# A change to a kernel

A Trainium2 kernel in raw Bass. Each change is traced through the code before it is run; then its result is given, and at the end why.

## The inputs

From the reference program:

~~~python
kernel_name = 'mk_xattn_ffn_d2_seqx_r8_7a8386'
~~~

The reference program's inputs, by name, type and shape:

~~~text
x: float32 [8, 128, 128]
ctx_768: float32 [8, 128, 96]
L0_xattn_Wq: float32 [128, 512]
L0_xattn_Wk: float32 [96, 512]
L0_xattn_Wv: float32 [96, 512]
L0_xattn_Wo: float32 [512, 128]
L0_xattn_bo: float32 [128]
L0_ffn_Wg: float32 [128, 8]
L0_ffn_W1: float32 [8, 128, 256]
L0_ffn_W2: float32 [8, 128, 256]
L0_ffn_W3: float32 [8, 256, 128]
L1_xattn_Wq: float32 [128, 128]
L1_xattn_bq: float32 [128]
L1_xattn_Wk: float32 [96, 128]
L1_xattn_bk: float32 [128]
L1_xattn_Wv: float32 [96, 128]
L1_xattn_bv: float32 [128]
L1_xattn_Wo: float32 [128, 128]
L1_xattn_bo: float32 [128]
L1_ffn_k0: bool [256, 512]
L1_ffn_k1: bool [512, 512]
L1_ffn_k2: bool [512, 128]
L1_ffn_s0: float32 []
L1_ffn_s1: float32 []
L1_ffn_s2: float32 []
~~~

## The kernel

This version passes the check below. Parts that the changes do not touch are left out, as marked.

~~~python
from contextlib import ExitStack
import concourse.bass as bass
from concourse import mybir
F32 = mybir.dt.float32
F32R = mybir.dt.float32r
I32 = mybir.dt.int32
U32 = mybir.dt.uint32
U8 = mybir.dt.uint8
ALU = mybir.AluOpType
ACT = mybir.ActivationFunctionType
X = mybir.AxisListType.X
P = 128
NB = 8
NP = NB // 2
TG = 512
NT = NB * P // TG
C = 128
CK = 96
CK1 = CK + 1
H0, D0 = 8, 64
I0 = H0 * D0
NC0 = I0 // P
E = 8
HID = 256
NH = HID // P
H1, D1 = 16, 8
NG = 4
NS = 4
VW = 32
F1, F2 = 512, 512
EPS = 1e-5
RSQRT_SEED = 0x5F3759DF
def f32(ap):
    return ap.bitcast(F32)
def program(nc, a, out):
    with ExitStack() as ctx:
        def sb(name, shape, dt=F32):
            return ctx.enter_context(nc.sbuf_tensor(name, shape, dt))
        def sem(name):
            return ctx.enter_context(nc.semaphore(name))
        x_sb = sb("x_sb", [P, NB, C])
        ctx_sb = sb("ctx_sb", [P, NB, CK])
        ident = sb("ident", [P, P])
# ... lines 44 to 76 left out
        sums = sb("sums", [P, 2, H0])
        rsum = sb("rsum", [P, 2, H0])
        o_both = qo[:, 1].rearrange("p a (k n) -> p a k n", k=2)
        v_st, oT = o_both[:, 0], o_both[:, 1]
# ... lines 81 to 101 left out
        wv1 = sb("wv1", [CK1, C])
        wo1 = sb("wo1", [C, C])
        bo1 = sb("bo1", [P, C])
        bq1 = sb("bq1", [2, C])
        bq1_r = sb("bq1_r", [2, C], F32R)
        bq1_p = sb("bq1_p", [2, C])
        bq1_s = sb("bq1_s", [P, NS * C], F32R)
        ones_r = sb("ones_r", [P, TG], F32R)
        row_i = sb("row_i", [P, 1], I32)
        bit_i = sb("bit_i", [P, 3], I32)
        is_lo = sb("is_lo", [P, 3])
        sign = sb("sign", [P, 3])
        part = sb("part", [P, 2, TG], F32R)
        k_st = sb("k_st", [P, NG, NB * P], F32R)
        h_a = sb("h_a", [P, 2, NG, TG], F32R)
        ov = sb("ov", [P, NG * P])
        rsum1 = sb("rsum1", [P, H1])
        o1 = sb("o1", [P, C])
        o1T = sb("o1T", [P, C])
        k0_i = sb("k0_i", [P, 2, F1 // 4], I32)
        k1_i = sb("k1_i", [P, F1 // P, F2 // 4], I32)
        k2_i = sb("k2_i", [P, F2 // P, C // 4], I32)
        k0_u, k1_u, k2_u = (k[:, :, :].bitcast(U8) for k in (k0_i, k1_i, k2_i))
        d0_w = sb("d0_w", [P, F1], F32R)
        d1_w = sb("d1_w", [P, F1 // P, F2], F32R)
        d2_w = sb("d2_w", [P, F2 // P, C], F32R)
        scale = sb("scale", [P, 3])
        scale2 = sb("scale2", [P, 3])
        h_c = sb("h_c", [P, 2, F1 // P, TG], F32R)
        uT = kT0[:, 0:2, :].rearrange("p t (c n) -> p t c n", c=NH)
        silu = kT0[:, 2, :].rearrange("p (c n) -> p c n", c=NH)
        relu = kT0[:, :, :].rearrange("p t (c n) -> p (t c) n", c=2)
        lgT = ctxT[0:E, :]
        v1 = kT0[:, 3, :].rearrange("p (b c) -> p b c", c=C)
        v_a = qo[:, :, :, :].rearrange("p z a (b h d) -> p (z a b) h d", h=H1, d=VW)
        wk1_hi, wk1_lo = h_c[0:CK1, 0, 0, :], h_c[0:CK1, 0, 1, :]
        wv0_hi, wv0_lo = h_a[0:CK, 0, 2, :], h_a[0:CK, 0, 3, :]
# ... lines 139 to 141 left out
        q_sh = h_a[:, 0, 0:2, :]
        p1T = probsT[:, :, :, :].rearrange("p a (r g) q -> p a r g q", r=2)
        h_b = k_st[:, :, :].rearrange("p (s g) (u n) -> p s (g u) n", s=2, u=2)
        D_ORDER = ([(0, 0, m) for m in range(4)] + [(1, 0, 0), (1, 0, 1), (1, 0, 2), (0, 1, 0), (0, 1, 1), (0, 1, 2),
# ... lines 146 to 149 left out
        ps = ctx.enter_context(nc.psum_tensor("ps", [P, 8, 512], F32))
        D_POOL = (0, 2, 8)
        D_VECTOR_FIRST = (1, 3)
        D_BANK = (1, 0, 2, 3, 4, 5)
        ND = len(D_BANK)
        D_PARTS = ((0, slice(0, TG)), (1, slice(0, TG // 2)), (1, slice(TG // 2, TG)))
        Y_BANK = (D_BANK[16 % ND], D_BANK[17 % ND], D_BANK[18 % ND])
        Y_TURN = (6, 7, 0)
        def lo_count(n):
            return sum((m in D_POOL) == (n in D_POOL) for m in range(n + 1))
        M0 = 6
        NK1 = 16 * NG * 3
        LN_BANK = ((M0, M0), (4, M0 + 1), (3, M0 + 1), (0, M0 + 1))
        S_BANK, E_BANK, W_BANK = 0, 2, 4
        def v0_bank(b):
            return 4 + b % 2 if b < NB - 1 else M0 + 1
        def s_bank(b, a):
            return E_BANK if (b, a) == (0, 1) else S_BANK
        def score_row(a, r):
            return 2 * (1 - a) + r
        def q_bank(n):
            return n if n < NG else 5 + 2 * (n % 2)
        def t_bank(b):
            return 5 if b < NB - 1 else M0
        def o_cols(b):
            return (W_BANK, 0) if b < NB - 1 else (M0, P)
        ld_k0, ld_v0, ld_q0, ld_w0, ld_w1, ld_d = (sem("ld_" + n) for n in ("k0", "v0", "q0", "w0", "w1", "d"))
        ld_x = [sem("ld_x0"), sem("ld_x1")]
        ld_ctx = [sem("ld_ctx0"), sem("ld_ctx1")]
# ... lines 179 to 197 left out
        k1_ps, k1_h, k1_l, k1_fill, k1_st, v1_ps, v1_ok = (
            sem(n) for n in ("k1_ps", "k1_h", "k1_l", "k1_fill", "k1_st", "v1_ps", "v1_ok"))
        c_q_ps, c_part, c_q, c_v, c_s, c_max, c_w, c_qa, c_st, c_exp, c_o, c_ov, c_ovT, c_rs, c_norm, \
            c_oT_ps, c_oT, c_wo, c_x = (
                sem("c_" + n) for n in ("q_ps", "part", "q", "v", "s", "max", "w", "qa", "st", "exp", "o",
                                        "ov", "ovT", "rs", "norm", "oT_ps", "oT", "wo", "x"))
        d_w, d_ps, d_relu_a, d_relu_v, d_yT, d_hi, d_lo, d_lo_p, d_y, d_yT_ps, d_x = (
            sem("d_" + n) for n in ("w", "ps", "relu_a", "relu_v", "yT", "hi", "lo", "lo_p", "y", "yT_ps", "x"))
        A = a
        def stacked(ap):
            return ap[:, :].rearrange("c (h d p) -> c h p d", p=NS, d=D1)
        def repeated(ap):
            return ap[:, :].rearrange("c (h d) -> c h d", d=D1).unsqueeze(2).to_broadcast([ap.shape[0], H1, NS, D1])
        def row(ap, n):
            return ap.rearrange("(o c) -> o c", o=1).to_broadcast([n, ap.shape[0]])
        block = ctx.enter_context(nc.Block())
        @block.sync
        def _(sp):
            def load_half(dst, src, t, done):
                sp.dma_start(dst[:, 4 * t:4 * t + 4, :], src[4 * t:4 * t + 4].rearrange("b t c -> t b c")).then_inc(done[t], 16)
            sp.dma_start(wk0, A["L0_xattn_Wk"]).then_inc(ld_k0, 16)
            for t in range(NT):
                load_half(ctx_sb, A["ctx_768"], t, ld_ctx)
            sp.dma_start(wv0[:, :], A["L0_xattn_Wv"]).then_inc(ld_v0, 16)
            load_half(x_sb, A["x"], 0, ld_x)
            sp.dma_start(wq0, A["L0_xattn_Wq"]).then_inc(ld_q0, 16)
            load_half(x_sb, A["x"], 1, ld_x)
            for dst, src in ((wo0[:, :, :], A["L0_xattn_Wo"].rearrange("(k p) c -> p k c", p=P)),
                             (bo0[:, :], row(A["L0_xattn_bo"], P)), (wg[:, :], A["L0_ffn_Wg"])):
                sp.dma_start(dst, src).then_inc(ld_w0, 16)
            for dst, src in ((wq1[:, :], A["L1_xattn_Wq"]), (wk1[0:CK, :], A["L1_xattn_Wk"]),
                             (wk1[CK:CK1, :], row(A["L1_xattn_bk"], 1)), (wv1[0:CK, :], A["L1_xattn_Wv"]),
                             (wv1[CK:CK1, :], row(A["L1_xattn_bv"], 1)), (bq1[:, :], row(A["L1_xattn_bq"], 2)),
                             (wo1[:, :], A["L1_xattn_Wo"]), (bo1[:, :], row(A["L1_xattn_bo"], P))):
                sp.dma_start(dst, src).then_inc(ld_w1, 16)
            for dst, src in ((k0_i[:, :, :], A["L1_ffn_k0"].rearrange("(k p) c -> p k c", p=P)),
                             (k1_i[:, :, :], A["L1_ffn_k1"].rearrange("(k p) c -> p k c", p=P)),
                             (k2_i[:, :, :], A["L1_ffn_k2"].rearrange("(k p) c -> p k c", p=P)),
                             (scale[:, 0:1], row(A["L1_ffn_s0"], P)), (scale[:, 1:2], row(A["L1_ffn_s1"], P)),
                             (scale[:, 2:3], row(A["L1_ffn_s2"], P))):
                sp.dma_start(dst, src).then_inc(ld_d, 16)
            def load_up(e, buf):
                sp.dma_start(w12[:, buf, 0:HID], A["L0_ffn_W1"][bass.ds(e, 1)].rearrange("o p h -> p (o h)")).then_inc(ld_up[buf], 16)
                sp.dma_start(w12[:, buf, HID:2 * HID], A["L0_ffn_W2"][bass.ds(e, 1)].rearrange("o p h -> p (o h)")).then_inc(ld_up[buf], 16)
            def load_down(e, buf):
                sp.dma_start(w3[:, buf, :, :], A["L0_ffn_W3"][bass.ds(e, 1)].rearrange("o (k p) c -> p (o k) c", p=P)).then_inc(ld_down[buf], 16)
            sp.wait_ge(split_w0, 3)
            for buf in range(2):
                load_up(buf, buf)
# ... lines 247 to 266 left out
        def _(pool):
            step = [0]
            def chain(ins):
                step[0] += 1
                ins.then_inc(pool_step, 1)
                pool.wait_ge(pool_step, step[0])
            def ln_root(s, t):
                pool.wait_ge(ln_seed, s + 1)
                bs = slice(4 * t, 4 * t + 4)
                v, y, h, z = ve[:, bs], rs[:, bs], nt[:, bs], nu[:, bs]
                chain(pool.tensor_tensor(h, y, y, ALU.mult))
                chain(pool.tensor_tensor(h, h, v, ALU.mult))
                chain(pool.tensor_scalar(z, h, -10.0 / 3, None, ALU.add))
                chain(pool.tensor_tensor(z, z, h, ALU.mult))
                chain(pool.tensor_scalar(z, z, 5.0, None, ALU.add))
                chain(pool.tensor_tensor(y, z, y, ALU.mult))
                chain(pool.tensor_tensor(h, y, y, ALU.mult))
                chain(pool.tensor_tensor(h, h, v, ALU.mult))
                chain(pool.tensor_scalar(h, h, -0.5 * 0.375 ** 3, 1.5 * 0.375, ALU.mult, ALU.add))
                pool.tensor_tensor(y, h, y, ALU.mult).then_inc(ln_rs, 1)
            def ln_scale(s, t):
                pool.wait_ge(ln_rs, s + 1)
                for b in range(4 * t, 4 * t + 4):
                    pool.tensor_scalar(xn[:, b, :], x_sb[:, b, :], meanvar[:, b, 0:1], rs[:, b:b + 1],
                                       ALU.subtract, ALU.mult).then_inc(ln_xn, 1)
            pool.memset(f32(ones[:, :]), 1.0).then_inc(const_ok, 1)
            chain(pool.memset(ident[:, :], 0.0))
            chain(pool.memset(zero[:, :], 0.0))
            pool.affine_select(out=ident[:, :], in_=ident[:, :], compare_op=ALU.not_equal, fill=1.0, base=0,
                               pattern=[[-1, P]], channel_multiplier=1).then_inc(const_ok, 1)
            pool.wait_ge(const_ok, 2)
            chain(pool.iota(iota_e[:, :, :], [[0, NB], [1, E]], base=0, channel_multiplier=0,
                            allow_small_or_imprecise_dtypes=True))
            pool.iota(row_i[:, :], [[0, 1]], base=0, channel_multiplier=1).then_inc(const_ok, 1)
            for loaded, w, hi, lo in ((ld_k0, wk0, wk0_hi[0:CK, :], wk0_lo[0:CK, :]), (ld_v0, wv0[:, :], wv0_hi, wv0_lo),
                                      (ld_q0, wq0, wq0_hi[:, :], wq0_lo[:, :])):
                pool.wait_ge(loaded, 16)
                chain(pool.tensor_copy(hi, w))
                pool.tensor_tensor(lo, w, f32(hi), ALU.subtract).then_inc(split_w0, 1)
            def split_repeated(w, hi, lo):
                chain(pool.tensor_copy(stacked(hi), repeated(w)))
                chain(pool.tensor_tensor(stacked(lo), repeated(w), stacked(f32(hi)), ALU.subtract))
                chain(pool.memset(stacked(f32(hi))[:, :, NS - 1, :], 0.0))
                pool.memset(stacked(f32(lo))[:, :, NS - 1, :], 0.0).then_inc(split_w1, 1)
            pool.wait_ge(ln_xn, 4)
            pool.wait_ge(ld_w1, 16 * 8)
            pool.wait_ge(split_w0, 3)
            chain(pool.tensor_copy(wk1_hi[:, 0:C], wk1[:, :]))
            pool.tensor_tensor(wk1_lo[:, 0:C], wk1[:, :], f32(wk1_hi[:, 0:C]), ALU.subtract).then_inc(split_w1, 1)
            pool.wait_ge(split_w1, 1)
            pool.memset(f32(ones_r[:, :]), 1.0).then_inc(split_w1, 1)
            pool.memset(f32(bq1_s[:, :]), 0.0).then_inc(split_w1, 1)
            pool.wait_ge(split_w1, 3)
            pool.wait_ge(ld_x[1], 16)
            ln_root(0, 1)
            ln_scale(0, 1)
            pool.wait_ge(ld_w0, 16 * 3)
            pool.wait_ge(a_norm, 2)
            for b in range(NB):
                pool.wait_ge(ln_xn, b + 1)
                pool.tensor_tensor(x_sb[:, b, :], x_sb[:, b, :], bo0[:, :], ALU.add).then_inc(xb0, 1)
            pool.wait_ge(xb0, NB)
            chain(pool.memset(ctxT[CK:CK1, :], 1.0))
            chain(pool.memset(f32(ctxT_hi[CK:CK1, :]), 1.0))
            pool.memset(f32(ctxT_lo[CK:CK1, :]), 0.0).then_inc(const_ok, 1)
            pool.wait_ge(const_ok, 4)
            def split_expert(e, buf):
                pool.wait_ge(ld_up[buf], (e - buf) * 16 + 32)
                if not isinstance(e, int) or e >= 2:
                    pool.wait_ge(b_g, e * 4 - 4)
                pool.tensor_tensor(w12_hi[:, buf, :], w12[:, buf, :], zero[:, :].to_broadcast([P, 2 * HID]),
                                   ALU.add).then_inc(b_hi, 1)
                pool.wait_ge(b_hi, e + 1)
                pool.tensor_tensor(w12_lo[:, buf, :], w12[:, buf, :], f32(w12_hi[:, buf, :]), ALU.subtract).then_inc(b_lo, 1)
# ... lines 341 to 344 left out
            ln_root(1, 0)
            pool.wait_ge(a_wo, NB)
            for buf in range(2):
                split_expert(2 + buf, buf)
            pool.wait_ge(masks, 6)
            pool.tensor_copy(k_st[:, :, :].rearrange("p g n -> p (g n)"),
                             is_lo[:, 1:2].to_broadcast([P, NG * NB * P])).then_inc(k1_fill, 1)
            pool.wait_ge(ld_d, 16 * 6)
            pool.tensor_scalar(d1_w[:, :, :], k1_u[:, :, :], 2.0, -1.0, ALU.mult, ALU.add).then_inc(d_w, 1)
            pool.tensor_scalar(d2_w[:, :, :], k2_u[:, :, :], 2.0, -1.0, ALU.mult, ALU.add).then_inc(d_w, 1)
            with pool.Fori(2, E // 2) as i:
                for buf in range(2):
                    split_expert(i * 2 + buf, buf)
            pool.memset(top_w, 0.0).then_inc(zeros_ok, 1)
            chain(pool.memset(qo[:, :, :, :], 0.0))
            chain(pool.memset(v_a[:, :, :, D1:D1 + 1], 1.0))
            pool.wait_ge(v1_ok, NT)
            pool.tensor_copy(v_a[:, :, :, 0:D1], v1.rearrange("p b (h d) -> p b h d", d=D1)).then_inc(c_v, 1)
            for b in range(NB):
                if b == 4:
                    ln_root(2, 1)
                    pool.wait_ge(ln_rs, 3)
                    chain(pool.tensor_tensor(nm[:, 4:NB], meanvar[:, 4:NB, 0], rs[:, 4:NB], ALU.mult))
                    pool.tensor_scalar(nm[:, 4:NB], nm[:, 4:NB], -1.0, None, ALU.mult).then_inc(ln_nm, 1)
                pool.wait_ge(ln_xn, 2 * NB + b + 1)
                pool.tensor_tensor(x_sb[:, b, :], x_sb[:, b, :], bo1[:, :], ALU.add).then_inc(xb1, 1)
            for n in D_POOL:
                layer, t, m = D_ORDER[n]
                pool.wait_ge(d_hi, n + 1)
                pool.wait_ge(d_relu_a, n // 2 + 1)
                h = h_at[layer, t]
                pool.tensor_tensor(h[:, 1, m, :], relu[:, n % ND, :], f32(h[:, 0, m, :]), ALU.subtract).then_inc(d_lo_p, 1)
        @block.tensor
        def _(pe):
            def keep_clock(n, bank):
                for _ in range(2 * n):
                    pe.matmul(ps[:, bank, 0:P], ones[:, 0:1].to_broadcast([P, P]), ones[:, :], start=True, stop=True)
            def keep_busy(n, bank):
                for _ in range(n):
                    pe.matmul(ps[:, bank, :], ones[:, :], ones_r[:, :], start=True, stop=True)
            def split3(dst, w_hi, w_lo, x_hi, x_lo, start=True, stop=True):
                pe.matmul(dst, w_hi, x_hi, start=start, stop=False)
                pe.matmul(dst, w_hi, x_lo, start=False, stop=False)
                return pe.matmul(dst, w_lo, x_hi, start=False, stop=stop)
            def ln_transposes(s, t):
                for k in range(4):
                    pe.wait_ge(ln_xn, NB * s + 4 * t + k + 1)
                    ins = pe.transpose(ps[:, LN_BANK[s][t], k * P:(k + 1) * P], xn[:, 4 * t + k, :], ident[:, :])
                ins.then_inc(ln_ps, 1)
            pe.wait_ge(const_ok, 1)
            keep_clock(8, 7)
            pe.wait_ge(const_ok, 2)
            for b in range(NB):
                if b % 4 == 0:
                    pe.wait_ge(ld_ctx[b // 4], 16)
                ins = pe.transpose(ps[0:CK, b // 4, (b % 4) * P:(b % 4 + 1) * P], ctx_sb[:, b, :], ident[:, :])
                if b % 4 == 3:
                    ins.then_inc(ctxT_ps, 1)
                if b == 3:
                    keep_clock(3, 7)
            def k0_keys(t, k, bank):
                sl = slice(t * TG, (t + 1) * TG)
                split3(ps[:, bank, :], wk0_hi[0:CK, k * P:(k + 1) * P], wk0_lo[0:CK, k * P:(k + 1) * P],
                       ctxT_hi[0:CK, sl], ctxT_lo[0:CK, sl]).then_inc(k0_ps, 1)
            def v0_values(b):
                sl = slice(b * P, (b + 1) * P)
                if b >= 2:
                    pe.wait_ge(v0_ok_a, b - 1)
                split3(ps[:, v0_bank(b), :], ctxT_hi[0:CK, sl], ctxT_lo[0:CK, sl], wv0_hi, wv0_lo).then_inc(v0_ps, 1)
# ... lines 414 to 427 left out
            def a_queries(p):
                for m in range(2):
                    for k in (2 * m, 2 * m + 1):
                        ins = split3(ps[:, M0 + m, (k % 2) * 2 * P:(k % 2 + 1) * 2 * P],
                                     wq0_hi[:, k * P:(k + 1) * P], wq0_lo[:, k * P:(k + 1) * P],
                                     xT_hi[:, bass.ds(p * 2 * P, 2 * P)], xT_lo[:, bass.ds(p * 2 * P, 2 * P)])
                    ins.then_inc(a_q_ps, 1)
            def a_scores(p, j):
                for h in range(H0):
                    if j == 0 and h % 4 == 0:
                        pe.wait_ge(a_qe if h == 0 else a_qo, p + 1)
                    rows, k = slice(h % 2 * D0, (h % 2 + 1) * D0), h // 2
                    b = p * 2 + j
                    ins = pe.matmul(ps[:, 2 * j + h % 2, k * P:(k + 1) * P], q0[rows, k, j * P:(j + 1) * P],
                                    kT0[rows, k, b * P:(b + 1) * P], start=True, stop=True)
                ins.then_inc(a_s, 1)
            def a_probs_turn(p, j):
                pe.wait_ge(a_norm, p * 2 + j + 1)
                if j == 1:
                    pe.wait_ge(a_pt_a, p * 3 + 2)
                elif isinstance(p, int) and p == 0:
                    pe.wait_ge(k0_ok_v, 4)
                for h in range(H0):
                    ins = pe.transpose(ps[:, 4 + h // 4, (h % 4) * P:(h % 4 + 1) * P], probs[:, j, h, :], ident[:, :])
                ins.then_inc(a_pt_ps, 1)
            def a_values(p, j):
                for h in range(H0):
                    if j == 1 and h == 0:
                        pe.wait_ge(a_pt_v, p + 1)
                    elif h % 4 == 0:
                        pe.wait_ge(a_pt_a, p * 3 + (2 * j + h // 4 + 1 - j))
                    rows = slice(h % 2 * D0, (h % 2 + 1) * D0)
                    ins = pe.matmul(ps[rows, M0 + j, (h // 2) * P:(h // 2 + 1) * P], v0[:, p * 2 + j, h * D0:(h + 1) * D0],
                                    probsT[:, j, h, :], start=True, stop=True)
                ins.then_inc(a_o, 1)
            def a_out(p, j, last):
                bank = (M0 if last else 4) + j
                pe.wait_ge(a_oT_a if j == 0 else a_oT_v, p + 1)
                for k in range(NC0):
                    ins = pe.matmul(ps[:, bank, 0:C], oT[:, j, k * P:(k + 1) * P], wo0[:, k, :],
                                    start=(k == 0), stop=(k == NC0 - 1))
                ins.then_inc(a_wo, 1)
            def a_step(p, first, last):
# ... lines 471 to 473 left out
                        keep_clock(4, 4)
                        a_probs_turn(p, 0)
                        pe.wait_ge(k0_ok_a, 3)
                        pe.wait_ge(k0_ok_v, 5)
                        a_queries(p + 1)
                        keep_clock(6, 0)
                    else:
                        a_queries(p + 1)
                        pe.wait_ge(a_x, p * 2)
                        a_probs_turn(p, 0)
                    a_scores(p + 1, 0)
                else:
                    pe.wait_ge(a_x, p * 2)
                    a_probs_turn(p, 0)
                    pe.wait_ge(const_ok, 4)
                    pe.wait_ge(ld_w1, 16 * 8)
                    for t in range(NT):
                        for b in range(4):
                            bs = (4 * t + b) * P
                            ins = pe.matmul(ps[:, t, b * C:(b + 1) * C], ctxT[:, bs:bs + P], wv1[:, :],
                                            start=True, stop=True)
                        ins.then_inc(v1_ps, 1)
                a_probs_turn(p, 1)
                a_values(p, 0)
                if not last:
                    a_scores(p + 1, 1)
                a_values(p, 1)
                if last:
                    ln_transposes(1, 0)
                if first:
                    pe.wait_ge(a_oT_a, 1)
# ... lines 505 to 520 left out
            k0_keys(1, 3, 5)
            k0_keys(1, 0, M0)
            pe.wait_ge(v0_ok_v, 1)
            k0_keys(1, 1, M0 + 1)
            a_step(0, True, False)
            pe.wait_ge(ln_lo, NT)
            pe.wait_ge(ln_hi, NT)
            for p in range(1, NP - 1):
                a_step(p, False, False)
            a_step(NP - 1, False, True)
            def k1_keys(t):
                sl = slice(t * TG, (t + 1) * TG)
                split3(ps[:, M0 + t, :], wk1_hi[:, 0:C], wk1_lo[:, 0:C], ctxT_hi[:, sl], ctxT_lo[:, sl]).then_inc(k1_ps, 1)
            pe.wait_ge(masks, 10)
            def gate_logits(t):
                split3(ps[0:E, 5 - t, :], wg_hi[:, :], wg_lo[:, :],
                       xT_hi[:, t * TG:(t + 1) * TG], xT_lo[:, t * TG:(t + 1) * TG]).then_inc(g_T, 1)
# ... lines 538 to 547 left out
            def b_down(q, slot, buf, i):
                pe.wait_ge(ld_down[buf], i * 16 + 16)
                pe.wait_ge(b_u, q * NH + NH)
                for k in range(4):
                    for c in range(NH):
                        ins = pe.matmul(ps[:, 4 + slot, k * C:(k + 1) * C], uT[:, slot, c, k * P:(k + 1) * P],
                                        w3[:, buf, c, :], start=(c == 0), stop=(c == NH - 1))
                ins.then_inc(b_y, 1)
# ... lines 556 to 601 left out
            def c_queries(n):
# ... lines 603 to 609 left out
                split3(ps[:, bank, :], wq1_hi[:, gs], wq1_lo[:, gs], xT_hi[:, sl], xT_lo[:, sl], stop=False)
                pe.matmul(ps[:, bank, :], bq1_s[:, gs], ones_r[:, :], start=False, stop=True).then_inc(c_q_ps, 1)
            def c_score(b, a, g, r):
                row = score_row(a, r)
                rows, bs = slice(32 * row, 32 * row + 32), slice(b * P, (b + 1) * P)
                return pe.matmul(ps[:, s_bank(b, a) + r, g * P:(g + 1) * P], q_all[rows, g, bs], k_st[rows, g, bs],
                                 start=True, stop=True, tile_position=(32 * row, 0))
            def c_shift_one(b, a, g, r):
                row = 2 * a + r
                rows = slice(32 * row, 32 * row + 32)
                return pe.matmul(ps[:, E_BANK + r, g * P:(g + 1) * P], k_st[rows, g, b * P:(b + 1) * P],
                                 q_sh[rows, b % 2, g * P:(g + 1) * P], start=True, stop=True, tile_position=(32 * row, 0))
            def c_scores(b, a):
                if b > 0:
                    pe.wait_ge(c_max, 1 if (b, a) == (1, 0) else 2 * b + a)
                for g in range(NG):
                    if b == 0 and a == 0 and g != 1:
                        pe.wait_ge(c_q, max(g + 1, 2))
                    for r in range(2):
                        ins = c_score(b, a, g, r)
                ins.then_inc(c_s, 1)
            def c_shifted(b, a):
                if a == 0:
                    pe.wait_ge(c_qa, b + 1)
                if 2 * b + a > 0:
                    pe.wait_ge(c_exp, 2 * b + a)
                for g in range(NG):
                    for r in range(2):
                        ins = c_shift_one(b, a, g, r)
                ins.then_inc(c_st, 1)
# ... lines 640 to 650 left out
                shifted.then_inc(c_st, 1)
                scores.then_inc(c_s, 1)
            def c_turn_max(b):
                pe.wait_ge(c_max, 2 * b + 2)
                if b >= 1:
                    pe.wait_ge(c_qa, b)
                if b >= 4:
                    pe.wait_ge(c_x, b - 3)
                for g in range(NG):
                    ins = pe.transpose(ps[:, W_BANK, g * P:(g + 1) * P], top_w[:, b % 2, g, :], ident[:, :])
                ins.then_inc(c_w, 1)
            def c_values(b, a):
                pe.wait_ge(c_exp, 2 * b + a + 1)
                if a == 0:
                    if b == 0:
                        pe.wait_ge(c_v, 1)
                    elif b == 1:
                        pe.wait_ge(c_q, NG * NT)
                    else:
                        pe.wait_ge(c_ov, b - 1)
                for r in range(2):
                    for g in range(NG):
                        ins = pe.matmul(ps[VW * g:VW * (g + 1), M0 + b % 2, (2 * a + r) * P:(2 * a + r + 1) * P],
                                        v_a[:, b, 4 * g + 2 * a + r, :], p1T[:, a, r, g, :], start=True, stop=True)
                ins.then_inc(c_o, 1)
            def c_tail(b, stage):
                bank = t_bank(b)
                if stage == 0:
                    pe.wait_ge(c_ov, b + 1)
                    if b == 0:
                        pe.wait_ge(c_q, NG * NT - 1)
                    else:
                        pe.wait_ge(c_oT, b)
                    for r in range(4):
                        ins = pe.transpose(ps[:, bank, r * P:(r + 1) * P], ov[:, r * P:(r + 1) * P], ident[:, :])
                    ins.then_inc(c_ovT, 1)
                elif stage == 1:
                    pe.wait_ge(c_norm, b + 1)
                    pe.transpose(ps[:, bank, 0:P], o1[:, :], ident[:, :]).then_inc(c_oT_ps, 1)
                else:
                    pe.wait_ge(c_oT, b + 1)
                    if b + 3 < NB:
                        pe.wait_ge(c_qa, b + 4)
                    elif b < NB - 1:
                        pe.wait_ge(c_x, b)
                    ob, oc = o_cols(b)
                    pe.matmul(ps[:, ob, oc:oc + C], o1T[:, :], wo1[:, :], start=True, stop=True).then_inc(c_wo, 1)
            def d_unit(n):
                layer, t, m = D_ORDER[n]
                sl, ms = slice(t * TG, (t + 1) * TG), slice(m * P, (m + 1) * P)
# ... lines 701 to 714 left out
                for i, (w_, x_) in enumerate(terms):
                    if n == 6 and i == 4:
                        ln_transposes(3, 1)
                    if n == 4 and i == 4:
                        keep_busy(4, M0 + 1)
                    if layer > 0 and i % 2 == 0:
                        made = D_ORDER.index((layer - 1, t, i // 2))
# ... lines 722 to 785 left out
            def d_last(part):
                t, cols = D_PARTS[part]
                for i in range(8):
                    k, half = i // 2, i % 2
                    if half == 0:
                        pe.wait_ge(d_lo, lo_count(D_ORDER.index((1, t, k))))
                    ins = pe.matmul(ps[:, Y_BANK[part], cols], d2_w[:, k, 0:P], h_at[1, t][:, half, k, cols],
                                    start=(i == 0), stop=(i == 7))
                ins.then_inc(d_ps, 1)
            def d_turn(part):
                t, cols = D_PARTS[part]
                pe.wait_ge(d_yT, part + 1)
                for c in range(cols.start, cols.stop, P):
                    ins = pe.transpose(ps[:, Y_TURN[part], c:c + P], yT[:, t, c:c + P], ident[:, :])
                ins.then_inc(d_yT_ps, 1)
# ... lines 801 to 807 left out
        def _(act):
            def table(function):
                act.activation(warm[:, :], zero[:, :], function)
            def ln_hi_copy(s, t):
                act.wait_ge(ln_ps, NT * s + t + 1)
                sl = slice(t * TG, (t + 1) * TG)
                act.activation(xT_hi[:, sl], ps[:, LN_BANK[s][t], :], ACT.Copy).then_inc(ln_hi, 1)
            for t in range(NT):
                act.wait_ge(ctxT_ps, t + 1)
                act.activation(ctxT_hi[0:CK, t * TG:(t + 1) * TG], ps[0:CK, t, :], ACT.Copy).then_inc(ctxT_h, 1)
            for t in range(NT):
                act.wait_ge(ctxT_ok, t + 1)
                act.activation(ctxT[0:CK, t * TG:(t + 1) * TG], ps[0:CK, t, :], ACT.Copy).then_inc(ctxT_f, 1)
            def k0_copy(t, k, bank):
                act.wait_ge(k0_ps, NC0 * t + (k + 2 * t) % NC0 + 1)
                act.activation(kT0[:, k, t * TG:(t + 1) * TG], ps[:, bank, :], ACT.Copy).then_inc(k0_ok_a, 1)
            def v0_copy(b):
                act.wait_ge(v0_ps, b + 1)
                act.activation(v0[:, b, :], ps[:, v0_bank(b), :], ACT.Copy).then_inc(v0_ok_a, 1)
            k0_copy(0, 0, 2)
            k0_copy(0, 2, 0)
# ... lines 829 to 833 left out
            def a_query_copy(n):
                act.wait_ge(a_q_ps, n + 2)
                act.activation(q0[:, 2:4, :], ps[:, M0 + 1, :].rearrange("p (k t) -> p k t", k=2), ACT.Copy,
                               scale=D0 ** -0.5).then_inc(a_qo, 1)
            def a_exp_heads(p, j, heads=range(H0)):
                act.wait_ge(a_max, p * 2 + j + 1)
                for h in heads:
                    ins = act.activation(probs[:, j, h, :], ps[:, 2 * j + h % 2, (h // 2) * P:(h // 2 + 1) * P], ACT.Exp,
                                         bias=negmax[:, j, h:h + 1], scale=1.0, accum_out=sums[:, j, h:h + 1])
                if heads[-1] == H0 - 1:
                    ins.then_inc(a_exp, 1)
            def a_oT_copy(p):
                act.wait_ge(a_o, p * 2 + 1)
                act.activation(oT[:, 0, :], ps[:, M0, :], ACT.Copy).then_inc(a_oT_a, 1)
            def a_probsT_copy(p, j):
                act.wait_ge(a_pt_ps, p * 2 + j + 1)
                for m in range(j, 2):
                    act.activation(probsT[:, j, 4 * m:4 * m + 4, :].rearrange("p h k -> p (h k)"), ps[:, 4 + m, :],
                                   ACT.Copy).then_inc(a_pt_a, 1)
            def a_step(p, first, last):
                if first:
# ... lines 855 to 859 left out
                if last:
                    for k in range(NT):
                        act.wait_ge(v1_ps, k + 1)
                        act.activation(v1[:, 4 * k:4 * k + 4, :], ps[:, k, :].rearrange("p (b c) -> p b c", c=C),
                                       ACT.Copy).then_inc(v1_ok, 1)
                a_probsT_copy(p, 1)
                if not last:
# ... lines 867 to 881 left out
            with act.Fori(1, NP - 1) as p:
                a_step(p, False, False)
            a_step(NP - 1, False, True)
            table(ACT.Silu)
            def b_silu_step(q):
                for c in range(NH):
                    v = q * NH + c
                    act.wait_ge(b_h, v + 1)
                    if not (isinstance(q, int) and q == 0):
                        act.wait_ge(b_u, v - 1)
                    act.activation(silu[:, c, :], ps[:, c, :], ACT.Silu).then_inc(b_silu, 1)
            def k1_high(t):
                act.wait_ge(k1_ps, t + 1)
                act.activation(k1_hi[:, t * TG:(t + 1) * TG], ps[:, M0 + t, :], ACT.Copy).then_inc(k1_h, 1)
            def gate_copy(t):
                act.wait_ge(g_T, t + 1)
                act.activation(lgT[:, t * TG:(t + 1) * TG], ps[0:E, 5 - t, :], ACT.Copy).then_inc(g_lT, 1)
            b_silu_step(0)
            ln_hi_copy(1, 1)
# ... lines 901 to 916 left out
            def c_query_signed(n):
                act.wait_ge(c_q_ps, n + 1)
                if n >= 2:
                    act.wait_ge(c_q, n - 1)
                elif n == 0:
                    act.wait_ge(masks, 10)
                act.activation(part[:, n % 2, :], ps[:, q_bank(n), :], ACT.Copy,
                               scale=sign[:, 0:1]).then_inc(c_part, 1)
            ln_hi_copy(2, 0)
            for n in range(NG):
                c_query_signed(n)
            def c_exp_half(b, a):
                act.wait_ge(c_st, 2 * b + a + 1)
                act.activation(p1T[:, a, :, :, :].rearrange("p r g q -> p r (g q)"), ps[:, E_BANK:E_BANK + 2, :], ACT.Exp,
                               scale=D1 ** -0.5).then_inc(c_exp, 1)
            def c_tail(b, stage):
                if stage == 0:
                    act.wait_ge(c_o, 2 * b + 2)
                    act.activation(ov[:, :], ps[:, M0 + b % 2, :], ACT.Copy).then_inc(c_ov, 1)
                else:
                    act.wait_ge(c_oT_ps, b + 1)
                    act.activation(o1T[:, :], ps[:, t_bank(b), 0:P], ACT.Copy).then_inc(c_oT, 1)
            def c_step(s):
                if s < NB:
                    c_exp_half(s, 0)
                if s <= 1:
                    c_query_signed(NG + 2 * s)
                if s == 1:
                    c_query_signed(NG + 3)
                if 1 <= s <= NB:
                    c_tail(s - 1, 0)
                if s >= 2:
                    c_tail(s - 2, 1)
                if s == NB - 1:
# ... lines 951 to 957 left out
            def d_high(n):
                layer, t, m = D_ORDER[n]
                if n in D_VECTOR_FIRST:
                    act.wait_ge(d_relu_v, n // 2 + 1)
                act.wait_ge(d_ps, n + 1)
                if n == 0:
                    act.wait_ge(masks, 10)
                act.activation(h_at[layer, t][:, 0, m, :], ps[:, D_BANK[n % ND], :], ACT.Relu,
                               scale=scale2[:, layer:layer + 1]).then_inc(d_hi, 1)
            def d_whole(n):
                layer = D_ORDER[n][0]
                if n >= ND + 4:
                    m = n - ND
                    act.wait_ge(d_lo_p if m in D_POOL else d_lo, lo_count(m))
                act.activation(relu[:, n % ND, :], ps[:, D_BANK[n % ND], :], ACT.Relu,
                               scale=scale2[:, layer:layer + 1]).then_inc(d_relu_a, 1)
            def d_evacuate(n):
                d_high(n)
                if n % 2 == 0:
                    d_whole(n)
# ... lines 978 to 991 left out
            for n, (t, cols) in enumerate(D_PARTS):
                act.wait_ge(d_ps, 16 + n + 1)
                act.activation(yT[:, t, cols], ps[:, Y_BANK[n], cols], ACT.Copy, scale=scale[:, 2:3]).then_inc(d_yT, 1)
        @block.vector
        def _(dve):
            nwt = [0]
            def ln_stats(b):
                dve.bn_stats(stats[:, b:b + 1, :].rearrange("p o s -> p (o s)") if isinstance(b, int) else
                             stats[:, bass.ds(b, 1), :].rearrange("p o s -> p (o s)"),
                             x_sb[:, b, :] if isinstance(b, int) else
                             x_sb[:, bass.ds(b, 1), :].rearrange("p o c -> p (o c)")).then_inc(ln_st, 1)
            def newton(ins):
                nwt[0] += 1
                ins.then_inc(ln_nw, 1)
                dve.wait_ge(ln_nw, nwt[0])
            def ln_moments(s, t):
                for b in range(4 * t, 4 * t + 4):
                    dve.wait_ge(ln_st, NB * s + b + 1)
                    dve.bn_aggr(meanvar[:, b, :], stats[:, b, :]).then_inc(ln_mv, 1)
            def ln_guess(s, t):
                bs = slice(4 * t, 4 * t + 4)
                ln_moments(s, t)
                dve.wait_ge(ln_mv, NB * s + 4 * t + 4)
                newton(dve.tensor_scalar(ve[:, bs], meanvar[:, bs, 1], EPS, None, ALU.add))
                newton(dve.tensor_scalar(nt[:, bs].bitcast(I32), ve[:, bs].bitcast(I32), 1, None, ALU.logical_shift_right))
                ins = dve.tensor_scalar(rs[:, bs].bitcast(I32), nt[:, bs].bitcast(I32), -1.0, float(RSQRT_SEED), ALU.mult, ALU.add)
                return ins
            def ln_seed_pool(s, t):
                ln_guess(s, t).then_inc(ln_seed, 1)
            def ln_root(s, t):
                ln_seed_only(s, t)
                ln_refine(t)
            def ln_seed_only(s, t):
                newton(ln_guess(s, t))
            def ln_refine(t):
                bs = slice(4 * t, 4 * t + 4)
                newton(dve.tensor_tensor(nt[:, bs], rs[:, bs], rs[:, bs], ALU.mult))
                newton(dve.tensor_tensor(nu[:, bs], nt[:, bs], ve[:, bs], ALU.mult))
                newton(dve.scalar_tensor_tensor(nt[:, bs], nu[:, bs], -10.0 / 3, nu[:, bs], ALU.add, ALU.mult))
                newton(dve.scalar_tensor_tensor(rs[:, bs], nt[:, bs], 5.0, rs[:, bs], ALU.add, ALU.mult))
                newton(dve.tensor_tensor(nt[:, bs], rs[:, bs], rs[:, bs], ALU.mult))
                newton(dve.scalar_tensor_tensor(nu[:, bs], nt[:, bs], -0.5 * 0.375 ** 3, ve[:, bs], ALU.mult, ALU.mult))
                newton(dve.scalar_tensor_tensor(rs[:, bs], nu[:, bs], 1.5 * 0.375, rs[:, bs], ALU.add, ALU.mult))
            def ln_scale(t):
                for b in range(4 * t, 4 * t + 4):
                    dve.tensor_scalar(xn[:, b, :], x_sb[:, b, :], meanvar[:, b, 0:1], rs[:, b:b + 1],
                                      ALU.subtract, ALU.mult).then_inc(ln_xn, 1)
            def ln_low(s, t):
                dve.wait_ge(ln_hi, NT * s + t + 1)
                sl = slice(t * TG, (t + 1) * TG)
                dve.tensor_tensor(xT_lo[:, sl], ps[:, LN_BANK[s][t], :], f32(xT_hi[:, sl]), ALU.subtract).then_inc(ln_lo, 1)
# ... lines 1043 to 1062 left out
            ln_scale(0)
            def k0_copy(t, k, bank):
                dve.wait_ge(k0_ps, NC0 * t + (k + 2 * t) % NC0 + 1)
                dve.tensor_copy(kT0[:, k, t * TG:(t + 1) * TG], ps[:, bank, :]).then_inc(k0_ok_v, 1)
            k0_copy(0, 1, 3)
            dve.wait_ge(ld_x[1], 16)
            for b in range(4, NB):
                ln_stats(b)
            ln_low(0, 0)
            k0_copy(0, 3, 1)
            def small_weights():
                dve.wait_ge(ld_d, 16 * 6)
                dve.tensor_tensor(d0_w[:, :], k0_u[:, 0, :], k0_u[:, 1, :], ALU.subtract).then_inc(d_w, 1)
                dve.tensor_scalar(scale2[:, :], scale[:, :], 2.0, None, ALU.mult).then_inc(masks, 1)
                dve.wait_ge(masks, 7)
                dve.tensor_scalar(scale2[:, 0:1], scale2[:, 0:1], 2.0, None, ALU.mult).then_inc(masks, 1)
                dve.wait_ge(ld_w0, 16 * 3)
                dve.tensor_copy(wg_hi[:, :], wg[:, :]).then_inc(masks, 1)
                dve.wait_ge(masks, 9)
                dve.tensor_tensor(wg_lo[:, :], wg[:, :], f32(wg_hi[:, :]), ALU.subtract).then_inc(masks, 1)
            def stack_bias():
                dve.wait_ge(masks, 10)
                dve.wait_ge(ld_w1, 16 * 8)
                dve.tensor_scalar(bq1_r[:, :], bq1[:, :], sign[0:2, 2:3], None, ALU.mult).then_inc(masks, 1)
                dve.wait_ge(masks, 11)
                dve.scalar_tensor_tensor(bq1_p[:, :], bq1[:, :], is_lo[0:2, 2:3], f32(bq1_r[:, :]), ALU.mult, ALU.add).then_inc(masks, 1)
                dve.wait_ge(masks, 12)
                dve.wait_ge(split_w1, 4)
                dve.tensor_copy(stacked(bq1_s[0:2, :])[:, :, 0:NS - 1, :], repeated(bq1_p)[:, :, 0:NS - 1, :]).then_inc(masks, 1)
            def a_query_copy(n):
                dve.wait_ge(a_q_ps, n + 1)
                dve.tensor_scalar(q0[:, 0:2, :], ps[:, M0, :].rearrange("p (k t) -> p k t", k=2), D0 ** -0.5, None,
                                  ALU.mult).then_inc(a_qe, 1)
            def a_rowmax(p, j):
                dve.wait_ge(a_s, p * 2 + j + 1)
                dve.tensor_reduce(negmax[:, j, :].rearrange("p (h a) -> p a h", a=2),
                                  ps[:, 2 * j:2 * j + 2, :].rearrange("p a (h k) -> p a h k", k=P),
                                  X, ALU.max, negate=True).then_inc(a_max, 1)
            def a_probsT_copy(p):
                dve.wait_ge(a_pt_ps, p * 2 + 2)
                dve.tensor_copy(probsT[:, 1, 0:4, :].rearrange("p h k -> p (h k)"), ps[:, 4, :]).then_inc(a_pt_v, 1)
            def a_normalise(p, j):
                dve.wait_ge(a_exp, p * 2 + j + 1)
                dve.reciprocal(rsum[:, j, :], sums[:, j, :]).then_inc(a_rs, 1)
                dve.wait_ge(a_rs, p * 2 + j + 1)
                dve.tensor_tensor(probs[:, j, :, :], probs[:, j, :, :],
                                  rsum[:, j, :].unsqueeze(2).to_broadcast([P, H0, P]), ALU.mult).then_inc(a_norm, 1)
            def a_oT_copy(p):
                dve.wait_ge(a_o, p * 2 + 2)
                dve.tensor_copy(oT[:, 1, :], ps[:, M0 + 1, :]).then_inc(a_oT_v, 1)
            def a_residual(p, j, last):
                dve.wait_ge(a_wo, p * 2 + j + 1)
                xs = x_sb[:, bass.ds(p * 2 + j, 1), :].rearrange("p o c -> p (o c)")
                dve.tensor_tensor(xs, ps[:, (M0 if last else 4) + j, 0:C], xs, ALU.add).then_inc(a_x, 1)
            def a_step(p, first, last):
                if last:
# ... lines 1119 to 1169 left out
            def b_gate(q, slot):
                for c in range(NH):
                    v = q * NH + c
                    dve.wait_ge(b_silu, v + 1)
                    dve.wait_ge(b_g, v + 1)
                    dve.tensor_tensor(uT[:, slot, c, :], ps[:, 2 + c, :], silu[:, c, :], ALU.mult).then_inc(b_u, 1)
# ... lines 1176 to 1184 left out
            def k1_low(t):
                dve.wait_ge(k1_h, t + 1)
                sl = slice(t * TG, (t + 1) * TG)
                dve.tensor_tensor(k1_lo[:, sl], ps[:, M0 + t, :], f32(k1_hi[:, sl]), ALU.subtract).then_inc(k1_l, 1)
            b_gate(0, 0)
            stack_bias()
# ... lines 1191 to 1247 left out
            def c_query_stack(n):
                g, t = n % NG, n // NG
                dve.wait_ge(c_part, n + 1)
                dve.scalar_tensor_tensor(q_all[:, g, t * TG:(t + 1) * TG], ps[:, q_bank(n), :],
                                         is_lo[:, 0:1], f32(part[:, n % 2, :]), ALU.mult, ALU.add).then_inc(c_q, 1)
            ln_seed_pool(2, 1)
            def c_top(b, a):
                dve.wait_ge(c_s, 2 * b + a + 1)
                top = top_w[:, b % 2, :, :].rearrange("p g (r m) -> p r g m", r=4)[:, score_row(a, 0):score_row(a, 0) + 2, :, NS - 1]
                dve.tensor_reduce(top, ps[:, s_bank(b, a):s_bank(b, a) + 2, :].rearrange("p r (g k) -> p r g k", g=NG), X, ALU.max,
                                  negate=True).then_inc(c_max, 1)
            def c_shift(b):
                dve.wait_ge(c_w, b + 1)
                dve.tensor_tensor(q_sh[:, b % 2, :].rearrange("p (g q) -> p g q", g=NG),
                                  ps[:, W_BANK, :].rearrange("p (g q) -> p g q", g=NG),
                                  f32(q_all[:, :, b * P:(b + 1) * P]), ALU.add).then_inc(c_qa, 1)
            def c_normalise(b):
                dve.wait_ge(c_ovT, b + 1)
                o = ps[:, t_bank(b), :].rearrange("p (r g d) -> p r g d", r=4, d=VW)
                rsum = rsum1[:, :].rearrange("p (r g) -> p r g", r=4)
                dve.reciprocal(rsum, o[:, :, :, D1]).then_inc(c_rs, 1)
                dve.wait_ge(c_rs, b + 1)
                if b >= 1:
                    dve.wait_ge(c_oT_ps, b)
                dve.tensor_tensor(o1[:, :].rearrange("p (g r d) -> p r g d", r=4, d=D1), o[:, :, :, 0:D1],
                                  rsum.unsqueeze(3).to_broadcast([P, 4, NG, D1]), ALU.mult).then_inc(c_norm, 1)
            def c_residual(b):
                dve.wait_ge(c_wo, b + 1)
                ob, oc = o_cols(b)
                dve.tensor_tensor(x_sb[:, b, :], ps[:, ob, oc:oc + C], x_sb[:, b, :], ALU.add).then_inc(c_x, 1)
                dve.wait_ge(c_x, b + 1)
                ln_stats(b)
            def c_step(s):
                if s == 0:
                    c_query_stack(NG)
                    c_shift(1)
                if s == 1:
                    c_query_stack(NG + 2)
                if s + 2 < NB:
                    c_top(s + 2, 0)
                if s == 1:
# ... lines 1289 to 1325 left out
            def d_low(n):
                layer, t, m = D_ORDER[n]
                h = h_at[layer, t]
                dve.wait_ge(d_hi, n + 1)
                dve.wait_ge(d_relu_a if n % 2 == 0 else d_relu_v, n // 2 + 1)
                dve.tensor_tensor(h[:, 1, m, :], relu[:, n % ND, :], f32(h[:, 0, m, :]), ALU.subtract).then_inc(d_lo, 1)
# ... lines 1332 to 1357 left out
_INS = ['x', 'ctx_768', 'L0_xattn_Wq', 'L0_xattn_Wk', 'L0_xattn_Wv', 'L0_xattn_Wo', 'L0_xattn_bo', 'L0_ffn_Wg',
# ... lines 1359 to 1361 left out
def kernel(**inputs):
# ... lines 1363 to 1368 left out
    for name in _INS:
# ... lines 1370 to 1374 left out
        args[name] = nc.dram_tensor(f"in_{name}", v.shape, _mybir.dt.from_np(v.dtype), kind="ExternalInput").ap()
    shape = inputs['x'].shape
    out = nc.dram_tensor("out_0", shape, _mybir.dt.float32, kind="ExternalOutput").ap()
# ... lines 1378 to 1381 left out
~~~

## The check

Each version is built for the chip and then run in the instruction-level simulator with its race detector on. The run must end, and the outputs must be finite and agree with the reference within bounds. A version can fail by a data race, a semaphore race, a deadlock, NaN or inf, wrong values, a read of memory that it has not written, or a refusal by the build. The simulator fills memory that was never written with NaN and refuses most reads of bytes that still belong to an earlier tile.

## Change 1, to the kernel above

~~~diff
--- before.py
+++ after.py
@@ -114,7 +114,7 @@
         part = sb("part", [P, 2, TG], F32R)
         k_st = sb("k_st", [P, NG, NB * P], F32R)
         h_a = sb("h_a", [P, 2, NG, TG], F32R)
-        ov = sb("ov", [P, NG * P])
+        ov = sb("ov", [P, 2 * P])
         rsum1 = sb("rsum1", [P, H1])
         o1 = sb("o1", [P, C])
         o1T = sb("o1T", [P, C])
@@ -225,10 +225,11 @@
             for dst, src in ((wo0[:, :, :], A["L0_xattn_Wo"].rearrange("(k p) c -> p k c", p=P)),
                              (bo0[:, :], row(A["L0_xattn_bo"], P)), (wg[:, :], A["L0_ffn_Wg"])):
                 sp.dma_start(dst, src).then_inc(ld_w0, 16)
+            wo1_in = A["L1_xattn_Wo"].rearrange("(g a n) c -> a g n c", g=NG, a=2)
             for dst, src in ((wq1[:, :], A["L1_xattn_Wq"]), (wk1[0:CK, :], A["L1_xattn_Wk"]),
                              (wk1[CK:CK1, :], row(A["L1_xattn_bk"], 1)), (wv1[0:CK, :], A["L1_xattn_Wv"]),
                              (wv1[CK:CK1, :], row(A["L1_xattn_bv"], 1)), (bq1[:, :], row(A["L1_xattn_bq"], 2)),
-                             (wo1[:, :], A["L1_xattn_Wo"]), (bo1[:, :], row(A["L1_xattn_bo"], P))):
+                             (wo1[0:C // 2, :], wo1_in[0]), (wo1[C // 2:C, :], wo1_in[1]), (bo1[:, :], row(A["L1_xattn_bo"], P))):
                 sp.dma_start(dst, src).then_inc(ld_w1, 16)
             for dst, src in ((k0_i[:, :, :], A["L1_ffn_k0"].rearrange("(k p) c -> p k c", p=P)),
                              (k1_i[:, :, :], A["L1_ffn_k1"].rearrange("(k p) c -> p k c", p=P)),
@@ -357,9 +358,15 @@
                     split_expert(i * 2 + buf, buf)
             pool.memset(top_w, 0.0).then_inc(zeros_ok, 1)
             chain(pool.memset(qo[:, :, :, :], 0.0))
-            chain(pool.memset(v_a[:, :, :, D1:D1 + 1], 1.0))
             pool.wait_ge(v1_ok, NT)
-            pool.tensor_copy(v_a[:, :, :, 0:D1], v1.rearrange("p b (h d) -> p b h d", d=D1)).then_inc(c_v, 1)
+            v_two = v_a.rearrange("p b (n r) w -> p b n r w", r=2)
+            v_one = v1.rearrange("p b (n r d) -> p b n r d", r=2, d=D1)
+            for r in range(2):
+                at = r * VW // 2
+                chain(pool.memset(v_two[:, :, :, r, at + D1:at + D1 + 1], 1.0))
+            for r in range(2):
+                at = r * VW // 2
+                pool.tensor_copy(v_two[:, :, :, r, at:at + D1], v_one[:, :, :, r, :]).then_inc(c_v, 1)
             for b in range(NB):
                 if b == 4:
                     ln_root(2, 1)
@@ -663,15 +670,15 @@
                 pe.wait_ge(c_exp, 2 * b + a + 1)
                 if a == 0:
                     if b == 0:
-                        pe.wait_ge(c_v, 1)
+                        pe.wait_ge(c_v, 2)
                     elif b == 1:
                         pe.wait_ge(c_q, NG * NT)
                     else:
                         pe.wait_ge(c_ov, b - 1)
                 for r in range(2):
                     for g in range(NG):
-                        ins = pe.matmul(ps[VW * g:VW * (g + 1), M0 + b % 2, (2 * a + r) * P:(2 * a + r + 1) * P],
-                                        v_a[:, b, 4 * g + 2 * a + r, :], p1T[:, a, r, g, :], start=True, stop=True)
+                        ins = pe.matmul(ps[VW * g:VW * (g + 1), M0 + b % 2, a * P:(a + 1) * P],
+                                        v_a[:, b, 4 * g + 2 * a + r, :], p1T[:, a, r, g, :], start=(r == 0), stop=(r == 1))
                 ins.then_inc(c_o, 1)
             def c_tail(b, stage):
                 bank = t_bank(b)
@@ -681,8 +688,8 @@
                         pe.wait_ge(c_q, NG * NT - 1)
                     else:
                         pe.wait_ge(c_oT, b)
-                    for r in range(4):
-                        ins = pe.transpose(ps[:, bank, r * P:(r + 1) * P], ov[:, r * P:(r + 1) * P], ident[:, :])
+                    for a in range(2):
+                        ins = pe.transpose(ps[:, bank, a * P:(a + 1) * P], ov[:, a * P:(a + 1) * P], ident[:, :])
                     ins.then_inc(c_ovT, 1)
                 elif stage == 1:
                     pe.wait_ge(c_norm, b + 1)
@@ -932,7 +939,7 @@
             def c_tail(b, stage):
                 if stage == 0:
                     act.wait_ge(c_o, 2 * b + 2)
-                    act.activation(ov[:, :], ps[:, M0 + b % 2, :], ACT.Copy).then_inc(c_ov, 1)
+                    act.activation(ov[:, :], ps[:, M0 + b % 2, 0:2 * P], ACT.Copy).then_inc(c_ov, 1)
                 else:
                     act.wait_ge(c_oT_ps, b + 1)
                     act.activation(o1T[:, :], ps[:, t_bank(b), 0:P], ACT.Copy).then_inc(c_oT, 1)
@@ -1263,14 +1270,13 @@
                                   f32(q_all[:, :, b * P:(b + 1) * P]), ALU.add).then_inc(c_qa, 1)
             def c_normalise(b):
                 dve.wait_ge(c_ovT, b + 1)
-                o = ps[:, t_bank(b), :].rearrange("p (r g d) -> p r g d", r=4, d=VW)
-                rsum = rsum1[:, :].rearrange("p (r g) -> p r g", r=4)
-                dve.reciprocal(rsum, o[:, :, :, D1]).then_inc(c_rs, 1)
+                o = ps[:, t_bank(b), 0:2 * P].rearrange("p (h d) -> p h d", d=VW // 2)
+                dve.reciprocal(rsum1[:, :], o[:, :, D1]).then_inc(c_rs, 1)
                 dve.wait_ge(c_rs, b + 1)
                 if b >= 1:
                     dve.wait_ge(c_oT_ps, b)
-                dve.tensor_tensor(o1[:, :].rearrange("p (g r d) -> p r g d", r=4, d=D1), o[:, :, :, 0:D1],
-                                  rsum.unsqueeze(3).to_broadcast([P, 4, NG, D1]), ALU.mult).then_inc(c_norm, 1)
+                dve.tensor_tensor(o1[:, :].rearrange("p (h d) -> p h d", d=D1), o[:, :, 0:D1],
+                                  rsum1[:, :].unsqueeze(2).to_broadcast([P, H1, D1]), ALU.mult).then_inc(c_norm, 1)
             def c_residual(b):
                 dve.wait_ge(c_wo, b + 1)
                 ob, oc = o_cols(b)
~~~

### Trace

**Step 1. The hunks, in order.**
- `ov` shrinks from `[P, 4*P]` to `[P, 2*P]`.
- SP queue: the `wo1` load becomes two loads, `wo1[0:64]` from `wo1_in[0]` and `wo1[64:128]` from `wo1_in[1]`. Each increments `ld_w1` by 16.
- Pool: `v_a` is filled per head parity. The ones columns are 8 and 24, the values sit at 0:8 and 16:24, and `c_v` is incremented twice.
- PE `c_values`: waits for `c_v` at 2, writes columns `a*P:(a+1)*P` of bank `M0 + b % 2`, and accumulates over r.
- PE `c_tail` stage 0: two transposes instead of four.
- ACT `c_tail` stage 0: copies `0:2*P`.
- DVE `c_normalise`: reads 256 columns as 16 heads of 16.

**Step 2. `ov`.** The ACT write is `ov[:, :]` from `ps[:, M0 + b % 2, 0:2 * P]`, 256 against 256. The PE reads are `ov[:, a*P:(a+1)*P]` for a = 0, 1, with last column 255. Nothing printed reads beyond that, so the smaller buffer is in bounds.

**Step 3. The row permutation of `wo1`.** `"(g a n) c -> a g n c"` with g=4, a=2 gives n=16. Source row = 32g + 16a + n, and it lands in row 64a + 16g + n. Does this match `o1`? That is settled in step 7. In shapes, the destination is `[64, 128]` and the source is `[4, 16, 128]`. Both hold 8192 elements and are walked in the same order. The destination keeps its partitions in dim 0, and the source is DRAM, where a split row dimension is harmless. Whether `dma_start` compares shapes or only counts is not shown, and the Trainium skill does not say. This remains a small risk of refusal.

**Step 4. The count on `ld_w1`.** The list is now `wq1`, `wk1[0:CK]`, `wk1[CK:CK1]`, `wv1[0:CK]`, `wv1[CK:CK1]`, `bq1`, `wo1` low, `wo1` high, `bo1`. That is nine DMAs and a final value of 144. It was eight, with a final value of 128. The waits on it are:
- Pool, before the `wk1` split: `pool.wait_ge(ld_w1, 16 * 8)`.
- PE, in the last `a_step`: `pe.wait_ge(ld_w1, 16 * 8)` before the `wv1` matmuls.
- DVE, `stack_bias`: `dve.wait_ge(ld_w1, 16 * 8)` before `bq1` is read.

No hunk touches any of them. Does 128 still mean that the data is there? Before the change 128 was the full sum, so every load had landed. Now 128 can be reached with 16 increments missing, and these may be one entire DMA or pieces of several. All nine are issued back to back on SP with no wait between them, so all may be in flight together.

**Step 5. Does the SP queue order rescue it?** The Trainium skill's page "DMA: Bandwidth & Descriptors" says completion is not FIFO per issuing engine. It adds that when DMAs in flight share a semaphore, a wait can pass on a later DMA's early engine increments while an earlier one has not landed. The shapes here differ, which makes this concrete. By that page k divides both slowest dimensions: the `wo1` halves have 64 against 4, so k = 4, and 12 of their 16 increments are posted at once by the sequencer. The `[1, C]` rows and the `[128, C]` loads take other counts. A value of 128 may therefore contain `bo1` and both `wo1` halves while `wk1` is still incomplete. The wait can be met by different increments, and the Pool read `chain(pool.tensor_copy(wk1_hi[:, 0:C], wk1[:, :]))` follows it directly.

Even if completion were in order, 128 would cover only the first eight loads. `bo1`, the ninth, is read at `pool.tensor_tensor(x_sb[:, b, :], x_sb[:, b, :], bo1[:, :], ALU.add)` with only the stale Pool wait printed for it. Could a left-out line wait for 144? `a_step` and `c_queries` are partly left out, but the printed Pool wait stands immediately before the printed `wk1` read, so no such line would repair that wait.

**Step 6. Filling `v_a`.** Head h = 2n + r. `memset(qo)` writes zero to everything and is chained. The wait for `v1_ok` at NT comes next. The ones go to column 8 for even heads and 24 for odd ones, each chained. The values go to 0:8 and 16:24. The two copies touch disjoint columns and each increments `c_v`, so the value 2 needs both, and PE waits for 2. Columns 9:16 and 25:32, and the other head's half, stay zero and written. `v1` is complete before it is read. This hunk holds.

**Step 7. Accumulation and layout.** For b=0, a=0, r=0 the four matmuls with start go to partitions 0, 32, 64 and 96 of bank 6, columns 0:128. At r=1 the four go to the same places without start. Four groups are open in one bank, one per quadrant. The Trainium skill's PSUM page says that groups in different quadrants of one bank are independent, so a start in g=1 leaves the bits of g=0 alone. At a=1 the start clears the bits of columns 0:128 too, but their group is complete and the data stays. The middle trip b=3 uses bank 7 and waits for `c_ov` at 2, so the copy for b=1 has left that bank. The last, b=7, uses bank 7 for values.

Row 32g + 16r + d in column block a holds head 4g + 2a + r. After transposition the column is 128a + 32g + 16r + d, so with d=16 the head slot is 8a + 2g + r. `o1` column = 64a + 16g + 8r + d. The original `Wo` row is 8(4g + 2a + r) + d = 32g + 16a + 8r + d, so n = 8r + d and the destination row is 64a + 16g + n. They agree, which settles step 3. Column 8 of each slot is the sum of exponentials (8 and 24 of the 32), which is positive.

**Step 8. Tail banks.** For b=7 the transposes write bank 6 columns 0:256. `c_normalise` reads 0:256, then stage 1 writes 0:128 after `c_norm`. Stage 2 writes 128:256 after `c_oT`, which itself follows `c_norm`. The reciprocal has `[P, 16]` on both sides, and the multiply has `[P, 16, 8]`, with one PSUM input and one SBUF input. Legal and ordered.

**Step 9. Weighing.** The arithmetic of the packed heads is consistent throughout. The fault is the ninth DMA on `ld_w1` against three waits that still say 128. It holds on every schedule in the sense a detector judges: the waited value is below the total of the unordered increments outstanding, so different sets of increments can satisfy it. Reported as a race on the semaphore it is C. If the detector orders a queue's completions, the unprotected `bo1` read would appear as a data race instead. A shape refusal for `wo1_in[0]` is possible but unsupported. The forecast is a semaphore race.

Verdict before the run: it fails with a semaphore race (chance of passing: 5 in 100).

### Result

The version failed with a semaphore race.

~~~text
SemaphoreRace: Pool (I-169) waits for semaphore $104 ld_w1 >= 128, which can be met by SP (I-62) (incremented it to 16), SP (I-63) (incremented it to 32), SP (I-64) (incremented it to 48), SP (I-65) (incremented it to 64), SP (I-66) (incremented it to 80), SP (I-67) (incremented it to 96), SP (I-68) (incremented it to 112), SP (I-69) (incremented it to 128) and also by SP (I-63) (incremented it to 32), SP (I-64) (incremented it to 48), SP (I-65) (incremented it to 64), SP (I-66) (incremented it to 80), SP (I-67) (incremented it to 96), SP (I-68) (incremented it to 112), SP (I-69) (incremented it to 128), SP (I-70) (incremented it to 144): on hardware the wait may pass after either.
~~~

## Trying a fix

Step 4 of the trace already found this: nine loads now raise `ld_w1`, to 144. The message shows Pool's wait for 128 met by I-62 to I-69 or by I-63 to I-70. The same stale `16 * 8` stands on PE and in `stack_bias`; the fix makes all three count nine.

~~~diff
--- before.py
+++ after.py
@@ -311,5 +311,5 @@
                 pool.memset(stacked(f32(lo))[:, :, NS - 1, :], 0.0).then_inc(split_w1, 1)
             pool.wait_ge(ln_xn, 4)
-            pool.wait_ge(ld_w1, 16 * 8)
+            pool.wait_ge(ld_w1, 16 * 9)
             pool.wait_ge(split_w0, 3)
             chain(pool.tensor_copy(wk1_hi[:, 0:C], wk1[:, :]))
@@ -494,5 +494,5 @@
                     a_probs_turn(p, 0)
                     pe.wait_ge(const_ok, 4)
-                    pe.wait_ge(ld_w1, 16 * 8)
+                    pe.wait_ge(ld_w1, 16 * 9)
                     for t in range(NT):
                         for b in range(4):
@@ -1090,5 +1090,5 @@
             def stack_bias():
                 dve.wait_ge(masks, 10)
-                dve.wait_ge(ld_w1, 16 * 8)
+                dve.wait_ge(ld_w1, 16 * 9)
                 dve.tensor_scalar(bq1_r[:, :], bq1[:, :], sign[0:2, 2:3], None, ALU.mult).then_inc(masks, 1)
                 dve.wait_ge(masks, 11)
~~~

A wait for 144 needs all nine increments, so no other set can meet it, and `wk1`, `wv1`, `bq1`, both `wo1` halves and `bo1` have landed. The nine loads supply exactly 144, so no wait starves. A left-out wait for 128, or a fault in the packed heads that this race hid, could still fail; the checked layout of `o1` against `wo1` makes a pass likely. Chance of passing: 87 in 100.

The patched version passed the check.

The run confirms that waits for `16 * 9` on Pool, PE and DVE pass the check with the packed heads and the permuted `wo1` kept; the patched version was not run on a chip. It cures the fault and gives up nothing of the change: as before it, each wait covers every load in the list. The three edits ran together, so none is proven alone. The forecast's left-out wait for 128 was a guess, and the pass shows no fault from one.

## Why change 1 failed

A wait on a semaphore shared by unordered DMAs identifies the finished loads only where it asks for the sum of all their increments, unless order protects the uncounted ones. Before the change `16 * 8` was that sum. On a chip the Trainium skill's "DMA: Bandwidth & Descriptors" gives the same rule: completion is not FIFO per issuing engine, so Pool could read an incomplete `wk1` (not run).

The trace in hindsight. The forecast was right. Step 4 decided it by recounting the loads and checking the three printed waits, and step 5 explained why SP issue order gives no protection. The side argument on `bo1` in steps 5 and 9 is false. Pool also passes the printed `pool.wait_ge(ld_d, 16 * 6)` before it reads `bo1`, and SP issues all six `ld_d` loads after `bo1`. If completions followed the queue order, that wait would cover `bo1`, and no data race on it would follow. The forecast does not rest on this. The result settles step 3's doubt about refusal: the build accepted `wo1_in[0]` as a source. The patched version keeps the packed heads and the permuted `wo1` unchanged, so its pass agrees with steps 6 to 8 in the simulator.

To carry over. When a change splits or adds a DMA in a loop that feeds one shared semaphore, recount the total and check every wait on it, on each engine: a wait meant to cover all the loads has to ask for the new full sum.
